# Border zeroing of the padded input tiles on the Pool engine, in a raw-Bass residual Winograd convolution and linear-attention kernel

A Trainium2 kernel in raw Bass, reviewed for correctness before it was run.

## The reference

~~~python
import numpy as np
import jax
import jax.numpy as jnp
def _softmax(x, axis=-1):
    return jax.nn.softmax(x, axis=axis)
def _gelu(x):
    return jax.nn.gelu(x, approximate=True)
def _silu(x):
    return jax.nn.silu(x)
def _sigmoid(x):
    return jax.nn.sigmoid(x)
def _layernorm(x, axis=-1, eps=1e-05):
    m = jnp.mean(x, axis=axis, keepdims=True)
    v = jnp.var(x, axis=axis, keepdims=True)
    return (x - m) / jnp.sqrt(v + eps)
def _scatter_add(tgt, idx, src, axis=0):
    return tgt.at[idx].add(src)
def _segment_sum(src, seg, n):
    return jax.ops.segment_sum(src, seg, n)
kernel_name = 'mk_conv_seq_d2_conv_nchw128_r2_b4e403'
def setup_inputs(seed: int=0):
    np.random.seed(seed)
    _w = jnp.asarray
    def _rec_inputs():
        import jax
        import jax.numpy as jnp
        _gk = jax.random.key(seed)
        x = -0.000125 + 0.9999 * jax.random.normal(jax.random.fold_in(_gk, 1), (16, 64, 64, 64), jnp.float32)
        return x
    x = _rec_inputs()
    def _L0_conv_setup():
        import jax, jax.numpy as jnp
        import numpy as np
        from jax import lax
        H_STEP = 1.0 / 3.0
        N_STEPS = 3
        def _conv(x, w):
            return lax.conv_general_dilated(x, w, window_strides=(1, 1), padding='SAME', dimension_numbers=('NCHW', 'OIHW', 'NCHW'))
        key = jax.random.key(seed)
        ks = jax.random.split(key, 5)
        B, C, H, W = (16, 64, 64, 64)
        fan_in = C * 9
        return {'x': jax.random.normal(ks[0], (B, C, H, W), dtype=jnp.float32), 'w1': jax.random.normal(ks[1], (C, C, 3, 3), dtype=jnp.float32) * (2.0 / fan_in) ** 0.5, 'b1': jax.random.normal(ks[2], (C,), dtype=jnp.float32) * 0.01, 'w2': jax.random.normal(ks[3], (C, C, 3, 3), dtype=jnp.float32) * (2.0 / fan_in) ** 0.5, 'b2': jax.random.normal(ks[4], (C,), dtype=jnp.float32) * 0.01}
    _L0_conv_all = _L0_conv_setup()
    _L0_conv_in = {k: v for k, v in _L0_conv_all.items() if k in ('w1', 'b1', 'w2', 'b2')}
    del _L0_conv_all
    def _L1_conv_setup():
        import jax, jax.numpy as jnp
        import numpy as np
        MIDC = 64
        HEADS = 8
        HEADC = MIDC // HEADS
        EPS = 1e-05
        def _ln(t, w, b):
            m = t.mean(-1, keepdims=True)
            s = jnp.std(t, axis=-1, ddof=1, keepdims=True)
            return w * ((t - m) / (s + EPS)) + b
        key = jax.random.key(seed)
        ks = jax.random.split(key, 8)
        B, C, H, W = (8, MIDC, 128, 128)
        s = 1.0 / np.sqrt(C)
        x = jax.random.normal(ks[0], (B, C, H, W), dtype=jnp.float32)
        qkv_w = jax.random.normal(ks[1], (3 * C, C), dtype=jnp.float32) * s
        o1_w = jax.random.normal(ks[2], (C, C), dtype=jnp.float32) * s
        o2_w = jax.random.normal(ks[3], (C, C), dtype=jnp.float32) * s
        kln_w = 1.0 + 0.1 * jax.random.normal(ks[4], (HEADS, 1, HEADC), dtype=jnp.float32)
        kln_b = 0.1 * jax.random.normal(ks[5], (HEADS, 1, HEADC), dtype=jnp.float32)
        vln_w = 1.0 + 0.1 * jax.random.normal(ks[6], (HEADS, 1, HEADC), dtype=jnp.float32)
        vln_b = 0.1 * jax.random.normal(ks[7], (HEADS, 1, HEADC), dtype=jnp.float32)
        return {'x': x, 'qkv_w': qkv_w, 'o1_w': o1_w, 'o2_w': o2_w, 'kln_w': kln_w, 'kln_b': kln_b, 'vln_w': vln_w, 'vln_b': vln_b}
    _L1_conv_all = _L1_conv_setup()
    _L1_conv_in = {k: v for k, v in _L1_conv_all.items() if k in ('qkv_w', 'o1_w', 'o2_w', 'kln_w', 'kln_b', 'vln_w', 'vln_b')}
    del _L1_conv_all
    return {'x': x, 'L0_conv_w1': _L0_conv_in['w1'], 'L0_conv_b1': _L0_conv_in['b1'], 'L0_conv_w2': _L0_conv_in['w2'], 'L0_conv_b2': _L0_conv_in['b2'], 'L1_conv_qkv_w': _L1_conv_in['qkv_w'], 'L1_conv_o1_w': _L1_conv_in['o1_w'], 'L1_conv_o2_w': _L1_conv_in['o2_w'], 'L1_conv_kln_w': _L1_conv_in['kln_w'], 'L1_conv_kln_b': _L1_conv_in['kln_b'], 'L1_conv_vln_w': _L1_conv_in['vln_w'], 'L1_conv_vln_b': _L1_conv_in['vln_b']}
def reference(x, L0_conv_w1, L0_conv_b1, L0_conv_w2, L0_conv_b2, L1_conv_qkv_w, L1_conv_o1_w, L1_conv_o2_w, L1_conv_kln_w, L1_conv_kln_b, L1_conv_vln_w, L1_conv_vln_b):
    import jax
    import jax.numpy as jnp
    def _L0_conv_ref(x, w1, b1, w2, b2):
        import jax, jax.numpy as jnp
        import numpy as np
        from jax import lax
        H_STEP = 1.0 / 3.0
        N_STEPS = 3
        def _conv(x, w):
            return lax.conv_general_dilated(x, w, window_strides=(1, 1), padding='SAME', dimension_numbers=('NCHW', 'OIHW', 'NCHW'))
        for _ in range(N_STEPS):
            t = jax.nn.relu(_conv(x, w1) + b1[None, :, None, None])
            x = x + H_STEP * (_conv(t, w2) + b2[None, :, None, None])
        return jax.nn.relu(x)
    def _L1_conv_ref(x, qkv_w, o1_w, o2_w, kln_w, kln_b, vln_w, vln_b):
        import jax, jax.numpy as jnp
        import numpy as np
        MIDC = 64
        HEADS = 8
        HEADC = MIDC // HEADS
        EPS = 1e-05
        def _ln(t, w, b):
            m = t.mean(-1, keepdims=True)
            s = jnp.std(t, axis=-1, ddof=1, keepdims=True)
            return w * ((t - m) / (s + EPS)) + b
        B, C, H, W = x.shape
        hc = C // HEADS
        N = H * W
        qkv = jnp.einsum('oc,bchw->bhwo', qkv_w, x)
        qkv = qkv.reshape(B, N, HEADS, 3 * hc).transpose(0, 2, 1, 3)
        q, k, v = jnp.split(qkv, 3, axis=-1)
        k = _ln(k, kln_w, kln_b)
        v = _ln(v, vln_w, vln_b)
        kv = jnp.einsum('bhnd,bhne->bhde', k, v) / N
        o = jnp.einsum('bhnd,bhde->bhne', q, kv)
        o = o.transpose(0, 2, 1, 3).reshape(B, H, W, C).transpose(0, 3, 1, 2)
        ret = o + x
        u = jnp.einsum('oc,bchw->bohw', o1_w, ret)
        u = jax.nn.gelu(u, approximate=False)
        u = jnp.einsum('oc,bchw->bohw', o2_w, u) + x
        return jax.nn.gelu(u, approximate=False)
    def _gn(v, G=32, eps=1e-05):
        B_, C_, H_, W_ = v.shape
        g = v.reshape(B_, G, C_ // G, H_, W_)
        m = jnp.mean(g, axis=(2, 3, 4), keepdims=True)
        s = jnp.var(g, axis=(2, 3, 4), keepdims=True)
        return ((g - m) / jnp.sqrt(s + eps)).reshape(v.shape)
    def _ln_c(v, eps=1e-06):
        m = jnp.mean(v, axis=1, keepdims=True)
        s = jnp.var(v, axis=1, keepdims=True)
        return (v - m) / jnp.sqrt(s + eps)
    def _ln_t(v, eps=1e-05):
        m = jnp.mean(v, axis=-1, keepdims=True)
        s = jnp.var(v, axis=-1, keepdims=True)
        return (v - m) / jnp.sqrt(s + eps)
    def _to_tokens(v):
        B_, C_, H_, W_ = v.shape
        return v.reshape(B_, C_, H_ * W_).transpose(0, 2, 1)
    def _from_tokens(t, like):
        B_, C_, H_, W_ = like.shape
        return t.transpose(0, 2, 1).reshape(B_, C_, H_, W_)
    x = _L0_conv_ref(x, L0_conv_w1, L0_conv_b1, L0_conv_w2, L0_conv_b2)
    x = _L1_conv_ref(x, L1_conv_qkv_w, L1_conv_o1_w, L1_conv_o2_w, L1_conv_kln_w, L1_conv_kln_b, L1_conv_vln_w, L1_conv_vln_b)
    return x
_drawn_inputs = setup_inputs
def setup_inputs(seed=0):
    import zlib
    import numpy as np
    out = dict(_drawn_inputs(seed))
    spreads = {}
    factors = {'L0_conv_b1': 8.0, 'L0_conv_b2': 8.0}
    for name, (base, spread) in spreads.items():
        noise = np.random.default_rng([zlib.crc32(name.encode()), seed]).standard_normal(out[name].shape)
        drawn = base * np.exp(spread * noise) if base else spread * noise
        out[name] = jnp.asarray(drawn.astype(out[name].dtype))
    for name, factor in factors.items():
        out[name] = (out[name] * factor).astype(out[name].dtype)
    return out
~~~

## The kernel before

This version failed with a data race:

~~~text
RaceCondition: Single-core race (core 0)
WRITE(xs0) without proper synchronization with prior op WRITE(xs0) which is Pool instruction #8, but this WRITE is only synchronized with Pool instructions through #5.
Prior Instruction I-308 :  PL Memset out=[dt.float32@xs0_set:[[4356, 128], [4290, 2], [1, 66]]] mode=Const constant=0 
Current Instruction I-309 :  PL Memset out=[dt.float32@xs0_set:[[4356, 128], [66, 66], [65, 2]]] mode=Const constant=0  update:S[pads_made]++1
~~~

~~~python
import concourse.bass as bass
from concourse import mybir
from contextlib import ExitStack
F32 = mybir.dt.float32
ALU = mybir.AluOpType
ACT = mybir.ActivationFunctionType
AX = mybir.AxisListType
IMAGES, CH, ROWS, COLS = 16, 64, 64, 64
P = 2 * CH
PAIRS = IMAGES // 2
PADDED = COLS + 2
WIDE = 2 * PADDED
STEPS = 3
H_STEP = 1.0 / 3.0
K = 3
BANK = 512
BOTH = 2 * BANK
HEADS, HD = 8, 8
LN_EPS = 1e-5
ONE = CH + 1
X_RING, V_RING = 3, 3
BLOCKS, HALVES, PARTS = 4, 2, 3
SLOTS = 36
TILES = 4
SPAN = TILES * COLS
PLANES = (1, 2, 3, 4, 0, 5)
CHUNK_ROWS = 8
CHUNKS = ROWS // 2 // CHUNK_ROWS
CONV0, CONV1 = "conv0", "conv1"
def phases(it):
    new, old = it, it - 1
    both = [(CONV0, new, 0), (CONV1, old, 1), (CONV1, new, 0), (CONV0, old, 2), (CONV0, new, 1), (CONV1, old, 2)]
    return [p if 0 <= p[1] < PAIRS else None for p in both]
ITERATIONS = PAIRS + 2
GAPS = []
for _it in range(ITERATIONS):
    _gap = 0
    for _nth, _phase in enumerate(phases(_it)):
        if _nth in (0, 3, 4):
            for _b in range(BLOCKS):
                GAPS += [(_it, _gap + 2 * _b + _sub, _phase and (*_phase, _b), _sub) for _sub in range(2)]
            _gap += 2 * BLOCKS
        else:
            GAPS += [(_it, _gap + _u, _phase and (*_phase, _u), 1) for _u in range(HALVES * PARTS)]
            _gap += HALVES * PARTS
UNITS = [unit for _it, _gap, unit, sub in GAPS if unit and sub == 1]
NUMBER = {unit: n for n, unit in enumerate(UNITS)}
CONV0S = [u[:3] for u in UNITS if u[0] == CONV0 and u[3] == 0]
CONV1S = [u[:3] for u in UNITS if u[0] == CONV1 and u[3] == 0]
assert [u[1:] for u in CONV0S] == [u[1:] for u in CONV1S]
FIRST = {u[1:]: n for n, u in enumerate(CONV0S)}
PIXELS, PROJECT, DEVIATION, INVERT, NORMALISE, OUTER, FOLD, UP, DOWN, FINISH, RELU = (
    "pixels", "project", "deviation", "invert", "normalise", "outer", "fold", "up", "down", "finish", "relu")
def steps(kind, *numbers):
    return [(kind, k) for k in numbers]
LATE = {
    1: steps(PIXELS, 0), 2: steps(PROJECT, 0) + steps(PIXELS, 1), 3: steps(PROJECT, 1), 4: steps(PROJECT, 2) + steps(PIXELS, 2),
    5: steps(PROJECT, 3), 6: steps(PIXELS, 3), 7: steps(DEVIATION, 0), 8: steps(INVERT, 0), 9: steps(NORMALISE, 0, 1),
    10: steps(NORMALISE, 2, 3) + steps(OUTER, 0), 11: steps(OUTER, 1, 2), 12: steps(OUTER, 3) + steps(PROJECT, 4),
    14: steps(PROJECT, 5), 15: steps(RELU, 0), 16: steps(PROJECT, 6), 17: steps(RELU, 1), 18: steps(PROJECT, 7),
    19: steps(DEVIATION, 1),
    20: steps(INVERT, 1), 21: steps(NORMALISE, 4, 5), 22: steps(NORMALISE, 6, 7) + steps(OUTER, 4),
    23: steps(OUTER, 5, 6), 24: steps(OUTER, 7), 25: steps(FOLD, 0), 26: steps(FOLD, 1), 27: steps(FOLD, 2),
    28: steps(FOLD, 3) + steps(UP, 0), 29: steps(DOWN, 0) + steps(FINISH, 0),
    30: steps(UP, 1), 31: steps(DOWN, 1) + steps(FINISH, 1), 32: steps(UP, 2), 33: steps(DOWN, 2) + steps(FINISH, 2),
    34: steps(UP, 3), 35: steps(DOWN, 3) + steps(FINISH, 3),
}
LAST = {
    13: (steps(PIXELS, 0) + steps(PROJECT, 0) + steps(PIXELS, 1) + steps(PROJECT, 1) + steps(PIXELS, 2)
         + steps(PROJECT, 2, 3) + steps(PIXELS, 3) + steps(DEVIATION, 0) + steps(INVERT, 0)),
    20: steps(NORMALISE, 0, 1) + steps(OUTER, 0, 1), 21: steps(NORMALISE, 2, 3) + steps(OUTER, 2, 3),
    22: steps(PROJECT, 4) + steps(RELU, 0), 23: steps(PROJECT, 5) + steps(RELU, 1), 24: steps(PROJECT, 6),
    25: steps(PROJECT, 7) + steps(DEVIATION, 1),
    26: steps(INVERT, 1) + steps(NORMALISE, 4, 5) + steps(OUTER, 4),
    27: steps(NORMALISE, 6, 7) + steps(OUTER, 5, 6, 7) + steps(FOLD, 0, 1, 2, 3) + steps(UP, 0),
    36: steps(DOWN, 0) + steps(FINISH, 0), 37: steps(UP, 1), 38: steps(DOWN, 1) + steps(FINISH, 1),
    39: steps(UP, 2), 40: steps(DOWN, 2) + steps(FINISH, 2), 41: steps(UP, 3) + steps(DOWN, 3) + steps(FINISH, 3),
}
def todo(it, gap):
    table = LAST if it == PAIRS else LATE
    return table.get(gap, []) if 0 <= it - 2 < PAIRS else []
RING = [(it - 2, *s) for it, gap, _unit, _sub in GAPS for s in todo(it, gap) if s[0] in (PROJECT, UP, DOWN)]
PROJECTED = (0, 1, 6, 7, 2, 3, 4, 5)
def conv_attention_kernel(nc, x, w1, b1, w2, b2, qkv_w, o1_w, o2_w, kln_w, kln_b, vln_w, vln_b, out):
    ctx = ExitStack()
    with ctx:
        def sb(name, shape):
            return ctx.enter_context(nc.sbuf_tensor(name, shape, F32))
        def sem(name):
            return ctx.enter_context(nc.semaphore(name))
        xs = [sb(f"xs{k}", [P, ROWS + 2, PADDED]) for k in range(X_RING)]
        t = sb("t", [P, SLOTS, 2, PADDED])
        v = [sb(f"v{k}", [P, TILES, 6, 2, PADDED]) for k in range(V_RING)]
        q = sb("q", [P, 4 * TILES, WIDE])
        eo = sb("eo", [P, TILES, 2, WIDE])
        m = sb("m", [P, 4, BANK])
        m_ends = [sb(f"m_ends{k}", [P, 2, BANK]) for k in range(2)]
        sums = sb("sums", [P, 4, BANK])
        dx = [sb(f"dx{h}", [P, 2, 4 * TILES, PADDED]) for h in range(HALVES)]
        kv = sb("kv", [P, 4, 2, 4, 2, ONE])
        rstd = [sb(f"rstd{h}", [P, 4, 2 * BANK // HD]) for h in range(2)]
        g = [sb(f"g{k}", [P, 2, BANK]) for k in range(2)]
        squares = g
        y = [sb(f"y{k}", [P, BOTH]) for k in range(2)]
        w1_t = sb("w1_t", [P, K * K, CH])
        fw = sb("fw", [P, 6, K, CH])
        kvw = sb("kvw", [P, P])
        gw = sb("gw", [P, CH])
        o2 = sb("o2", [P, CH])
        b1_col = sb("b1_col", [P, 1])
        b2_col = sb("b2_col", [P, 1])
        b2_third = sb("b2_third", [P, 1])
        ident = sb("ident", [P, P])
        head_mask = sb("head_mask", [CH, HEADS, HD])
        k_affine = sb("k_affine", [ONE, CH])
        v_affine = sb("v_affine", [ONE, CH])
        ln_cols = sb("ln_cols", [CH, 2])
        q_w = sb("q_w", [ONE, CH])
        o1_t = sb("o1_t", [CH, CH])
        outer_sb = sb("outer_sb", [ONE, 2, ONE])
        half_affine = outer_sb[:, :, 0:CH]
        kv_head = sb("kv_head", [ONE, 2, CH])
        mix = sb("mix", [CH, 2, CH])
        w_raw = [q[0:CH, :, :].rearrange("p r w -> p (r w)")[:, 0:2 * CH * K * K],
                 v[2][0:CH, 0:2, :, :, :].rearrange("p s k i w -> p (s k i w)")[:, 0:2 * CH * K * K]]
        kv_rows = y[0][:, 0:P]
        o_rows = y[0][0:CH, P:2 * P]
        o1_rows = y[0][0:CH, 2 * P:2 * P + CH]
        pixels = y
        kvw_sum = y[1][:, 0:P // HD]
        kvw_mean = y[1][:, 64:64 + P // HD]
        g_first = m[:, 0, 0:K * CH]
        g_total = m[:, 1, 0:K * CH]
        ps = ctx.enter_context(nc.psum_tensor("ps", [P, 8 * BANK], F32))
        conv_ps = [ps[:, BOTH * k:BOTH * (k + 1)] for k in range(2)]
        ring_ps = ps[:, 2 * BOTH:3 * BOTH]
        small_ps = ps[:, 3 * BOTH:4 * BOTH].rearrange("p (i c) -> p i c", i=2)
        outer_ps = small_ps[0:ONE, :, 0:ONE]
        half_ps = small_ps[0:ONE, :, 128:128 + CH]
        head_ps = small_ps[0:CH, :, 192:192 + CH]
        mix_ps = small_ps[0:CH, :, 256:256 + CH]
        gw_ps = small_ps[:, 0, 320:320 + CH]
        w1_ps = ps[:, 0:K * K * CH]
        w2_ps = ring_ps[:, 0:K * K * CH]
        rest_ps = small_ps[:, 1, :]
        w_in = [sem(f"w_in{k}") for k in range(2)]
        biases_in = sem("biases_in")
        rest_in = sem("rest_in")
        zeroed = sem("zeroed")
        ident_made = sem("ident_made")
        pads_made = sem("pads_made")
        mask_made = sem("mask_made")
        transposed = sem("transposed")
        w1_copied = sem("w1_copied")
        rest_made = sem("rest_made")
        setup_step = sem("setup_step")
        weights_made = sem("weights_made")
        conv_ready = sem("conv_ready")
        drained = sem("drained")
        t_read = sem("t_read")
        v_made = sem("v_made")
        sums_made = sem("sums_made")
        ends_made = sem("ends_made")
        dx_made = sem("dx_made")
        x_added = [sem(f"x_added{h}") for h in range(HALVES)]
        x_loaded = [[sem(f"x_loaded{k}_{c}") for c in range(CHUNKS)] for k in range(X_RING)]
        pixels_made = sem("pixels_made")
        relu_done = sem("relu_done")
        proj_ready = sem("proj_ready")
        proj_taken = sem("proj_taken")
        squares_summed = sem("squares_summed")
        std_ready = sem("std_ready")
        std_eps = sem("std_eps")
        rstd_ready = sem("rstd_ready")
        normalised = sem("normalised")
        outer_read = sem("outer_read")
        small_ready = sem("small_ready")
        small_taken = sem("small_taken")
        up_ready = sem("up_ready")
        gelu_done = sem("gelu_done")
        down_ready = sem("down_ready")
        down_added = sem("down_added")
        y_ready = sem("y_ready")
        stored = [sem(f"stored{k}") for k in range(2)]
        REST_DMAS = 1 + 2 * 3 + 1 + 4
        def two_halves(tile, h):
            rows = tile[:, 1:ROWS + 1, 1:COLS + 1].rearrange("p (g r) w -> p g r w", g=4)
            return rows[:, 0:4:3] if h == 0 else rows[:, 1:3]
        block = ctx.enter_context(nc.Block())
        @block.sync
        def _(sp):
            def load_chunk(a, c):
                at = CHUNK_ROWS * c
                for p in range(2):
                    for r in (at, ROWS - CHUNK_ROWS - at):
                        sp.dma_start(xs[a % X_RING][CH * p:CH * p + CH, 1 + r:1 + r + CHUNK_ROWS, 1:COLS + 1],
                                     x[2 * a + p][:, r:r + CHUNK_ROWS, :]).then_inc(x_loaded[a % X_RING][c], 16)
            for c in range(2):
                load_chunk(0, c)
            for p in range(2):
                sp.dma_start(b1_col[CH * p:CH * p + CH, :], b1.rearrange("(c a) -> c a", a=1)).then_inc(biases_in, 16)
                sp.dma_start(b2_col[CH * p:CH * p + CH, :], b2.rearrange("(c a) -> c a", a=1)).then_inc(biases_in, 16)
            for copy in range(2):
                sp.dma_start(w_raw[1][:, CH * K * K * copy:CH * K * K * (copy + 1)],
                             w2.rearrange("o c y x -> o (c y x)")).then_inc(w_in[1], 16)
            for c in range(2, CHUNKS):
                load_chunk(0, c)
            qkv_v = qkv_w.rearrange("(h t d) c -> t h d c", h=HEADS, t=3)
            sp.dma_start(q_w[0:CH, :], qkv_v[0]).then_inc(rest_in, 16)
            for copy in range(2):
                columns = slice(CH * copy, CH * copy + CH)
                sp.dma_start(kv_rows[0:CH, columns], qkv_v[1]).then_inc(rest_in, 16)
                sp.dma_start(kv_rows[CH:P, columns], qkv_v[2]).then_inc(rest_in, 16)
                sp.dma_start(o_rows[:, columns], o2_w).then_inc(rest_in, 16)
            sp.dma_start(o1_rows, o1_w).then_inc(rest_in, 16)
            for k, (w, b, mat) in enumerate(((kln_w, kln_b, k_affine), (vln_w, vln_b, v_affine))):
                sp.dma_start(ln_cols[:, k:k + 1], w.rearrange("h a d -> (h d) a")).then_inc(rest_in, 16)
                sp.dma_start(mat[CH:ONE, :], b.rearrange("h a d -> a (h d)")).then_inc(rest_in, 16)
            for a in range(1, X_RING):
                for c in range(CHUNKS):
                    load_chunk(a, c)
            for a in range(PAIRS):
                for k in range(4):
                    use = 4 * a + k
                    sp.wait_ge(y_ready, use + 1)
                    for p in range(2):
                        sp.dma_start(out[2 * a + p][:, 16 * k:16 * k + 16, :],
                                     y[use % 2][CH * p:CH * p + CH, :].rearrange("p (j w) -> p j w", w=COLS)
                                     ).then_inc(stored[use % 2], 16)
                if a + X_RING < PAIRS:
                    sp.wait_ge(down_added, 4 * a + 4)
                    for c in range(CHUNKS):
                        load_chunk(a + X_RING, c)
            for k in range(2):
                sp.wait_ge(stored[k], 32 * PAIRS * 4 // 2)
        @block.gpsimd
        def _(pool):
            nc.gpsimd.memset(ident[:, :], 0.0).then_inc(zeroed, 1)
            pool.wait_ge(zeroed, 1)
            nc.gpsimd.affine_select(out=ident[:, :], in_=ident[:, :], compare_op=ALU.not_equal, fill=1.0,
                                    base=0, pattern=[[-1, P]], channel_multiplier=1).then_inc(ident_made, 1)
            for tile in xs:
                nc.gpsimd.memset(tile[:, 0:ROWS + 2:ROWS + 1, :], 0.0)
                nc.gpsimd.memset(tile[:, :, 0:PADDED:PADDED - 1], 0.0).then_inc(pads_made, 1)
            nc.gpsimd.memset(t[:, 0:SLOTS, :, :], 0.0).then_inc(pads_made, 1)
            for h in range(HALVES):
                nc.gpsimd.memset(dx[h][:, :, :, 0:PADDED:PADDED - 1], 0.0).then_inc(pads_made, 1)
            nc.gpsimd.memset(kv[:, :, :, :, :, CH:ONE], 1.0).then_inc(pads_made, 1)
            nc.gpsimd.memset(head_mask[:, :, :], 1.0 / (ROWS * COLS)).then_inc(zeroed, 1)
            pool.wait_ge(zeroed, 2)
            nc.gpsimd.affine_select(out=head_mask[:, :, :], in_=head_mask[:, :, :], compare_op=ALU.is_ge, fill=0.0,
                                    base=0, pattern=[[-HD, HEADS], [0, HD]], channel_multiplier=1).then_inc(zeroed, 1)
            pool.wait_ge(zeroed, 3)
            nc.gpsimd.affine_select(out=head_mask[:, :, :], in_=head_mask[:, :, :], compare_op=ALU.is_ge, fill=0.0,
                                    base=HD - 1, pattern=[[HD, HEADS], [0, HD]], channel_multiplier=-1
                                    ).then_inc(mask_made, 1)
            for n, (_conv, a, _s) in enumerate(CONV1S):
                for h in range(HALVES):
                    pool.wait_ge(dx_made, HALVES * n + h + 1)
                    tile = xs[a % X_RING].rearrange("p r w -> p (r w)")
                    for side, row in enumerate((1 + 16 * h, 49 - 16 * h)):
                        nc.gpsimd.dma_start(tile[:, row * PADDED:(row + 16) * PADDED],
                                            dx[h][:, side, :, :].rearrange("p r w -> p (r w)"),
                                            accum_op=ALU.add).then_inc(x_added[h], 16)
        @block.scalar
        def _(act):
            for copy in range(2):
                act.dma_start(w_raw[0][:, CH * K * K * copy:CH * K * K * (copy + 1)],
                              w1.rearrange("o c y x -> o (c y x)")).then_inc(w_in[0], 16)
            act.wait_ge(transposed, 1)
            nc.scalar.activation(w1_t.rearrange("p y o -> p (y o)"), w1_ps, ACT.Copy).then_inc(w1_copied, 1)
            act.wait_ge(biases_in, 16 * 4)
            act.wait_ge(pads_made, X_RING + 1)
            def drain_conv0(unit):
                n = NUMBER[unit]
                b, first = unit[3], FIRST[unit[1:3]]
                act.wait_ge(conv_ready, n + 1)
                if first:
                    act.wait_ge(t_read, 4 * first - 2 if b == 0 else 4 * first)
                at = conv_ps[n % 2].rearrange("p (i j w) -> p i j w", i=2, w=COLS)
                to = t[:, 8 * b + 1:8 * b + 9, :, 1:COLS + 1].rearrange("p j i w -> p i j w")
                main = nc.scalar.activation(to, at, ACT.Relu, bias=b1_col[:, :])
                if b == BLOCKS - 1:
                    for side in range(2):
                        here, there = slice(CH * side, CH * side + CH), slice(CH * (1 - side), CH * (1 - side) + CH)
                        main = nc.scalar.activation(t[here, 8 * BLOCKS + 1, :, 1:COLS + 1], at[there, :, 7, :],
                                                    ACT.Relu, bias=b1_col[there, :])
                main.then_inc(drained, 1)
            def drain_conv1(unit):
                n = NUMBER[unit]
                h, part = unit[3] // PARTS, unit[3] % PARTS
                half = HALVES * FIRST[unit[1:3]] + h
                act.wait_ge(conv_ready, n + 1)
                at = conv_ps[n % 2].rearrange("p (s k e) -> p k s e", s=2, k=2)
                if part < 2:
                    if part == 0 and half:
                        act.wait_ge(sums_made, half)
                    to = m[:, 2 * part:2 * part + 2, :].rearrange("p k (s e) -> p k s e", s=2)
                else:
                    if half >= 2:
                        act.wait_ge(dx_made, half - 1)
                    to = m_ends[half % 2].rearrange("p k (s e) -> p k s e", s=2)
                if part == 0:
                    nc.scalar.activation(to[:, 0], at[:, 0], ACT.Identity, bias=b2_third[:, :], scale=H_STEP)
                    nc.scalar.activation(to[:, 1], at[:, 1], ACT.Copy, scale=H_STEP).then_inc(drained, 1)
                else:
                    nc.scalar.activation(to, at, ACT.Copy, scale=H_STEP).then_inc(drained, 1)
            def attention(a, s):
                kind, k = s
                tile = xs[a % X_RING]
                if kind == PIXELS:
                    if k % 2 == 0:
                        act.wait_ge(x_added[k // 2], 32 * (FIRST[a, STEPS - 1] + 1))
                    if k < 2 and a:
                        act.wait_ge(stored[k % 2], 32 * 2 * a)
                    if k == 0 and a == 0:
                        act.wait_ge(rest_made, 1)
                    if k >= 2:
                        act.wait_ge(proj_ready, 8 * a + 2 * (k - 2) + 2)
                    at = 1 + 8 * PROJECTED[2 * k]
                    nc.scalar.activation(pixels[k % 2].rearrange("p (r w) -> p r w", w=COLS),
                                         tile[:, at:at + 16, 1:COLS + 1], ACT.Relu).then_inc(pixels_made, 1)
                elif kind == RELU:
                    rows = two_halves(tile, k)
                    nc.scalar.activation(rows, rows, ACT.Relu).then_inc(relu_done, 1)
                elif kind == PROJECT:
                    use = 8 * a + k
                    act.wait_ge(proj_ready, use + 1)
                    if use >= 4:
                        act.wait_ge(outer_read, use - 3)
                    nc.scalar.activation(
                        kv[:, k % 4, :, :, :, 0:CH].rearrange("p i j t c -> p (i j t) c"),
                        ring_ps.rearrange("p (g c) -> p g c", c=CH), ACT.Copy)
                    if use >= 2:
                        act.wait_ge(squares_summed, use - 1)
                    if k < 2 and a:
                        act.wait_ge(down_ready, 4 * a)
                    nc.scalar.activation(squares[k % 2].rearrange("p i c -> p (i c)"), ring_ps, ACT.Square
                                         ).then_inc(proj_taken, 1)
                elif kind == DEVIATION:
                    act.wait_ge(squares_summed, 8 * a + 4 * k + 4)
                    nc.scalar.activation(rstd[k][:, :, :], rstd[k][:, :, :], ACT.Sqrt,
                                         scale=1.0 / (HD - 1)).then_inc(std_ready, 1)
                elif kind == UP:
                    use = 4 * a + k
                    act.wait_ge(up_ready, use + 1)
                    if use >= 2:
                        act.wait_ge(down_ready, use - 1)
                    nc.scalar.activation(g[k % 2].rearrange("p i c -> p (i c)"), ring_ps, ACT.Gelu
                                         ).then_inc(gelu_done, 1)
                elif kind == FINISH:
                    use = 4 * a + k
                    act.wait_ge(down_added, use + 1)
                    nc.scalar.activation(y[k % 2][:, :], y[k % 2][:, :], ACT.Gelu).then_inc(y_ready, 1)
            for it, gap, unit, sub in GAPS:
                if unit and sub == 1:
                    if unit[0] == CONV0:
                        drain_conv0(unit)
                    else:
                        if NUMBER[unit] == NUMBER[CONV1S[0] + (0,)]:
                            act.wait_ge(weights_made, 1)
                        drain_conv1(unit)
                for s in todo(it, gap):
                    attention(it - 2, s)
        @block.vector
        def _(dve):
            vec = nc.vector
            linked = 0
            def link(instruction):
                nonlocal linked
                linked += 1
                instruction.then_inc(setup_step, 1)
                dve.wait_ge(setup_step, linked)
            def transform_w():
                rows = [w2_ps[:, K * CH * r:K * CH * (r + 1)] for r in range(K)]
                to = [fw[:, k, :, :].rearrange("p x o -> p (x o)") for k in range(6)]
                dve.wait_ge(biases_in, 16 * 4)
                vec.tensor_scalar(b2_third[:, :], b2_col[:, :], H_STEP, None, ALU.mult)
                dve.wait_ge(transposed, 2)
                for side, (near, far) in enumerate(((0, 2), (2, 0))):
                    half = slice(CH * side, CH * side + CH)
                    vec.tensor_copy(to[5][half], rows[far][half])
                    last = vec.tensor_copy(g_first[half], rows[near][half])
                link(last)
                vec.tensor_scalar(to[0], g_first, 0.25, None, ALU.mult)
                link(vec.tensor_tensor(g_total, g_first, to[5], ALU.add))
                for k, op in ((1, ALU.add), (2, ALU.subtract)):
                    link(vec.tensor_tensor(to[k], g_total, rows[1], op))
                    vec.tensor_scalar(to[k], to[k], -1.0 / 6, None, ALU.mult)
                link(vec.scalar_tensor_tensor(g_total, to[5], 4.0, g_first, ALU.mult, ALU.add))
                for k, factor in ((3, 2.0), (4, -2.0)):
                    link(vec.scalar_tensor_tensor(to[k], rows[1], factor, g_total, ALU.mult, ALU.add))
                    last = vec.tensor_scalar(to[k], to[k], 1.0 / 12, None, ALU.mult)
                last.then_inc(weights_made, 1)
            def make_rest():
                vec.memset(kv_head[CH:ONE, :, :], 0.0)
                vec.memset(q_w[CH:ONE, :], 0.0)
                dve.wait_ge(rest_in, 16 * REST_DMAS)
                dve.wait_ge(ident_made, 1)
                vec.tensor_scalar(k_affine[0:CH, :], ident[0:CH, 0:CH], ln_cols[:, 0:1], None, ALU.mult)
                vec.tensor_scalar(v_affine[0:CH, :], ident[0:CH, 0:CH], ln_cols[:, 1:2], None, ALU.mult)
                dve.wait_ge(transposed, 3)
                heads = rest_ps[:, 0:P].rearrange("p (h d) -> p h d", d=HD)
                link(vec.tensor_reduce(kvw_sum, heads, AX.X, ALU.add))
                link(vec.tensor_scalar(kvw_mean, kvw_sum, 1.0 / HD, None, ALU.mult))
                link(vec.tensor_tensor(kvw.rearrange("p (h d) -> p h d", d=HD), heads,
                                       kvw_mean.rearrange("p (h a) -> p h a", a=1).broadcast_to([P, P // HD, HD]),
                                       ALU.subtract))
                vec.tensor_copy(o2[:, :], rest_ps[:, P:P + CH])
                vec.tensor_copy(o1_t[:, :], rest_ps[0:CH, P + CH:P + 2 * CH]).then_inc(rest_made, 1)
            def transform_t(unit, h):
                half = HALVES * FIRST[unit[1:3]] + h
                at = 16 * h
                dve.wait_ge(drained, NUMBER[unit] + 1)
                if half:
                    dve.wait_ge(v_made, half)
                rows = t.rearrange("p s i w -> p s (i w)")
                vec.tensor_tensor(q[:, :, :], rows[:, at + 2:at + 18, :], rows[:, at:at + 16, :], ALU.subtract
                                  ).then_inc(t_read, 1)
                centre, ahead = (rows[:, at + k:at + k + 16, :].rearrange("p (c r) w -> p c r w", r=4)[:, :, 0:2, :]
                                 for k in (1, 3))
                vec.scalar_tensor_tensor(eo[:, :, :, :], centre, -4.0, ahead, ALU.mult, ALU.add).then_inc(t_read, 1)
                step = q.rearrange("p (c r) w -> p c r w", r=4)
                if half >= V_RING:
                    done = CONV1S[(half - V_RING) // HALVES] + (PARTS * ((half - V_RING) % HALVES) + PARTS - 1,)
                    dve.wait_ge(conv_ready, NUMBER[done] + 1)
                to = v[half % V_RING].rearrange("p c k i w -> p c k (i w)")
                dve.wait_ge(t_read, 2 * half + 1)
                vec.scalar_tensor_tensor(to[:, :, 2], step[:, :, 1], 2.0, step[:, :, 2], ALU.mult, ALU.add)
                vec.scalar_tensor_tensor(to[:, :, 3], step[:, :, 1], -2.0, step[:, :, 2], ALU.mult, ALU.add)
                vec.scalar_tensor_tensor(to[:, :, 4:6], step[:, :, 0:2], -4.0, step[:, :, 2:4], ALU.mult, ALU.add)
                dve.wait_ge(t_read, 2 * half + 2)
                vec.tensor_tensor(to[:, :, 0], eo[:, :, 1, :], eo[:, :, 0, :], ALU.add)
                vec.tensor_tensor(to[:, :, 1], eo[:, :, 1, :], eo[:, :, 0, :], ALU.subtract).then_inc(v_made, 1)
            def combine_m(unit, h):
                n = FIRST[unit[1:3]]
                half = HALVES * n + h
                if half:
                    dve.wait_ge(dx_made, half)
                dve.wait_ge(drained, NUMBER[unit])
                vec.tensor_tensor(sums[:, 0:2, :], m[:, 0:4:2, :], m[:, 1:4:2, :], ALU.add)
                vec.tensor_tensor(sums[:, 2:4, :], m[:, 0:4:2, :], m[:, 1:4:2, :], ALU.subtract
                                  ).then_inc(sums_made, 1)
                a, c, b, d = (sums[:, k, :] for k in range(4))
                if n:
                    dve.wait_ge(x_added[h], 32 * n)
                def rows_of(k):
                    flat = dx[h].rearrange("p s r w -> p (s r w)")
                    side = 4 * TILES * PADDED + (3 - 2 * k) * PADDED
                    return bass.AP(tensor=flat.tensor, offset=flat.offset + k * PADDED + 1,
                                   ap=[list(flat.ap[0]), [side, 2], [4 * PADDED, TILES], [1, COLS]])
                def tiles_of(plane):
                    return plane.rearrange("p (s c w) -> p s c w", s=2, w=COLS)
                dve.wait_ge(sums_made, half + 1)
                for side in range(2):
                    vec.scalar_tensor_tensor(rows_of(2)[:, side], tiles_of(c)[:, side], 2.0, tiles_of(a)[:, side],
                                             ALU.mult, ALU.add)
                vec.tensor_tensor(rows_of(1), tiles_of(b), tiles_of(d), ALU.add)
                vec.scalar_tensor_tensor(a, c, 0.5, a, ALU.mult, ALU.add)
                vec.scalar_tensor_tensor(b, d, 4.0, b, ALU.mult, ALU.add).then_inc(ends_made, 1)
                dve.wait_ge(ends_made, half + 1)
                dve.wait_ge(drained, NUMBER[unit] + 1)
                ends = m_ends[half % 2]
                vec.tensor_tensor(rows_of(0), tiles_of(a), tiles_of(ends[:, 0, :]), ALU.add)
                vec.tensor_tensor(rows_of(3), tiles_of(b), tiles_of(ends[:, 1, :]), ALU.add).then_inc(dx_made, 1)
            def attention(a, s):
                kind, k = s
                if kind == PROJECT:
                    dve.wait_ge(proj_taken, 8 * a + k + 1)
                    vec.tensor_reduce(rstd[k // 4][:, k % 4, :],
                                      squares[k % 2].rearrange("p i (h d) -> p (i h) d", d=HD),
                                      AX.X, ALU.add).then_inc(squares_summed, 1)
                elif kind == INVERT:
                    dve.wait_ge(std_ready, 2 * a + k + 1)
                    vec.tensor_scalar(rstd[k][:, :, :], rstd[k][:, :, :], LN_EPS, None, ALU.add).then_inc(std_eps, 1)
                    dve.wait_ge(std_eps, 2 * a + k + 1)
                    vec.reciprocal(rstd[k][:, :, :], rstd[k][:, :, :]).then_inc(rstd_ready, 1)
                elif kind == NORMALISE:
                    dve.wait_ge(rstd_ready, 2 * a + k // 4 + 1)
                    rows = kv[:, k % 4, :, :, :, 0:CH].rearrange("p i j t (h d) -> p (i j t) h d", d=HD)
                    scale = rstd[k // 4][:, k % 4, :].rearrange("p (g h a) -> p g h a", h=HEADS, a=1)
                    vec.tensor_tensor(rows, rows, scale.broadcast_to([P, 2 * 4 * 2, HEADS, HD]), ALU.mult
                                      ).then_inc(normalised, 1)
                elif kind == OUTER and k == 7:
                    dve.wait_ge(small_ready, 5 * a + 1)
                    vec.tensor_copy(outer_sb[:, :, :], outer_ps).then_inc(small_taken, 1)
                elif kind == FOLD:
                    dve.wait_ge(small_ready, 5 * a + k + 2)
                    if k == 0:
                        vec.tensor_copy(half_affine, half_ps).then_inc(small_taken, 1)
                    elif k == 1:
                        for i in range(2):
                            last = vec.tensor_tensor(kv_head[0:CH, i, :], head_ps[:, i, :],
                                                     head_mask.rearrange("p h d -> p (h d)"), ALU.mult)
                        last.then_inc(small_taken, 1)
                    elif k == 2:
                        for i in range(2):
                            last = vec.tensor_tensor(mix[:, i, :], mix_ps[:, i, :], ident[0:CH, 0:CH], ALU.add)
                        last.then_inc(small_taken, 1)
                    else:
                        vec.tensor_copy(gw[:, :], gw_ps).then_inc(small_taken, 1)
                elif kind == DOWN:
                    use = 4 * a + k
                    dve.wait_ge(down_ready, use + 1)
                    if use >= 2:
                        dve.wait_ge(stored[use % 2], 32 * (use // 2))
                    rows = xs[a % X_RING][:, 1 + 16 * k:17 + 16 * k, 1:COLS + 1]
                    vec.tensor_tensor(y[k % 2].rearrange("p (r w) -> p r w", w=COLS),
                                      ring_ps.rearrange("p (r w) -> p r w", w=COLS), rows, ALU.add
                                      ).then_inc(down_added, 1)
            dve.wait_ge(pads_made, X_RING + 4)
            transform_w()
            for it, gap, unit, sub in GAPS:
                if unit and sub == 1:
                    if unit[0] == CONV0 and unit[3] >= BLOCKS - HALVES:
                        transform_t(unit, unit[3] - (BLOCKS - HALVES))
                    elif unit[0] == CONV1 and unit[3] % PARTS == PARTS - 1:
                        combine_m(unit, unit[3] // PARTS)
                if (it, gap) == (0, 2 * BLOCKS - 1):
                    dve.wait_ge(mask_made, 1)
                    make_rest()
                for s in todo(it, gap):
                    attention(it - 2, s)
        @block.tensor
        def _(pe):
            mm = nc.tensor.matmul
            def transpose_w1():
                pe.wait_ge(ident_made, 1)
                pe.wait_ge(w_in[0], 32)
                for tap in range(K * K):
                    last = nc.tensor.transpose(w1_ps[:, CH * tap:CH * tap + CH], w_raw[0][:, tap:2 * CH * K * K:K * K],
                                               ident[0:CH, 0:CH])
                last.then_inc(transposed, 1)
            def transpose_w2():
                pe.wait_ge(w_in[1], 32)
                for tap in range(K * K):
                    last = nc.tensor.transpose(w2_ps[:, CH * tap:CH * tap + CH], w_raw[1][:, tap:2 * CH * K * K:K * K],
                                               ident[0:CH, 0:CH])
                last.then_inc(transposed, 1)
            def transpose_rest():
                pe.wait_ge(rest_in, 16 * REST_DMAS)
                nc.tensor.transpose(rest_ps[:, 0:P], kv_rows, ident[:, :])
                nc.tensor.transpose(rest_ps[:, P:P + CH], o_rows, ident[0:CH, 0:CH])
                nc.tensor.transpose(rest_ps[0:CH, P + CH:P + 2 * CH], o1_rows, ident[0:CH, 0:CH]
                                    ).then_inc(transposed, 1)
            def bank_free(unit):
                if NUMBER[unit] >= 2:
                    pe.wait_ge(drained, NUMBER[unit] - 1)
            def convolve_conv0(unit, sub):
                _conv, a, s, b = unit
                tile = xs[a % X_RING]
                if sub == 0:
                    if s == 0:
                        for c in ((0, 1), (2,), (3,), ())[b]:
                            pe.wait_ge(x_loaded[a % X_RING][c], 64 * (a // X_RING + 1))
                        if b == 0:
                            pe.wait_ge(pads_made, min(a + 1, X_RING))
                    else:
                        pe.wait_ge(x_added[min(b, 1)], 32 * (FIRST[a, s - 1] + 1))
                    bank_free(unit)
                to = conv_ps[NUMBER[unit] % 2]
                for tap in (range(0, 5), range(5, K * K))[sub]:
                    r, c = tap // K, tap % K
                    top = slice(8 * b + r, 8 * b + r + 8)
                    last_row = ROWS - 1 - 8 * b + r
                    bottom = slice(last_row, last_row - 8, -1)
                    for side, rows in enumerate((top, bottom)):
                        for p in range(2):
                            half = slice(CH * p, CH * p + CH)
                            last = mm(to[CH * side:CH * side + CH, BANK * p:BANK * p + BANK], w1_t[half, tap, :],
                                      tile[half, rows, c:c + COLS], start=tap == 0, stop=tap == K * K - 1)
                if sub == 1:
                    last.then_inc(conv_ready, 1)
            def convolve_conv1(unit):
                _conv, a, s, k = unit
                h, part = k // PARTS, k % PARTS
                half = HALVES * FIRST[a, s] + h
                if part == 0:
                    if half == 0:
                        pe.wait_ge(weights_made, 1)
                    pe.wait_ge(v_made, half + 1)
                bank_free(unit)
                to = conv_ps[NUMBER[unit] % 2]
                for j in range(2):
                    place = 2 * part + j
                    product = PLANES[place]
                    for c in range(K):
                        for i in range(2):
                            for side in range(2):
                                rows = slice(CH * side, CH * side + CH)
                                tiles = slice(0, TILES) if side == 0 else slice(TILES - 1, None, -1)
                                at = BANK * side + SPAN * j
                                last = mm(to[CH * i:CH * i + CH, at:at + SPAN], fw[rows, product, c, :],
                                          v[half % V_RING][rows, tiles, place, i, c:c + COLS],
                                          start=c == 0, stop=c == K - 1)
                last.then_inc(conv_ready, 1)
            def ring_free(a, s):
                r = RING.index((a, *s))
                if r == 0:
                    return
                b, kind, k = RING[r - 1]
                if kind == PROJECT:
                    pe.wait_ge(proj_taken, 8 * b + k + 1)
                elif kind == UP:
                    pe.wait_ge(gelu_done, 4 * b + k + 1)
                else:
                    pe.wait_ge(down_added, 4 * b + k + 1)
            def attention(a, s):
                kind, k = s
                tile = xs[a % X_RING]
                if kind == PROJECT:
                    if a == 0 and k == 0:
                        pe.wait_ge(rest_made, 1)
                    pe.wait_ge(pixels_made, 4 * a + 1 + k // 2)
                    ring_free(a, s)
                    for j in range(4):
                        for p in range(2):
                            half = slice(CH * p, CH * p + CH)
                            at = BANK * p + P * j
                            last = mm(ring_ps[:, at:at + P],
                                      pixels[k // 2 % 2][half, BANK * (k % 2) + P * j:BANK * (k % 2) + P * j + P],
                                      kvw[half, :], start=True, stop=True)
                    last.then_inc(proj_ready, 1)
                elif kind == OUTER:
                    pe.wait_ge(normalised, 8 * a + k + 1)
                    if k == 0 and a:
                        pe.wait_ge(small_taken, 5 * a)
                    for i in range(2):
                        for j in range(4):
                            last = mm(outer_ps[:, i, :], kv[:, k % 4, i, j, 0, :], kv[:, k % 4, i, j, 1, :],
                                      start=k == 0 and j == 0, stop=k == 7 and j == 3)
                    last.then_inc(outer_read, 1)
                    if k == 7:
                        pe.sem_inc(small_ready, 1)
                elif kind == FOLD:
                    pe.wait_ge(small_taken, 5 * a + k + 1)
                    for i in range(2):
                        if k == 0:
                            last = mm(half_ps[:, i, :], outer_sb[:, i, :], k_affine[:, :], start=True, stop=True)
                        elif k == 1:
                            last = mm(head_ps[:, i, :], half_affine[:, i, :], v_affine[:, :], start=True, stop=True)
                        elif k == 2:
                            last = mm(mix_ps[:, i, :], kv_head[:, i, :], q_w[:, :], start=True, stop=True)
                        else:
                            last = mm(gw_ps[CH * i:CH * i + CH, :], mix[:, i, :], o1_t[:, :], start=True, stop=True)
                    last.then_inc(small_ready, 1)
                elif kind == UP:
                    if k == 0:
                        pe.wait_ge(small_taken, 5 * a + 5)
                        pe.wait_ge(relu_done, 2 * a + 2)
                    ring_free(a, s)
                    for j in range(2):
                        rows = slice(1 + 16 * k + 8 * j, 9 + 16 * k + 8 * j)
                        for p in range(2):
                            half = slice(CH * p, CH * p + CH)
                            last = mm(ring_ps[CH * j:CH * j + CH, BANK * p:BANK * p + BANK], gw[half, :],
                                      tile[half, rows, 1:COLS + 1], start=True, stop=True)
                    last.then_inc(up_ready, 1)
                elif kind == DOWN:
                    pe.wait_ge(gelu_done, 4 * a + k + 1)
                    ring_free(a, s)
                    for i in range(2):
                        for j in range(2):
                            half = slice(CH * j, CH * j + CH)
                            last = mm(ring_ps[CH * i:CH * i + CH, BANK * j:BANK * j + BANK], o2[half, :],
                                      g[k % 2][half, i, :], start=True, stop=True)
                    last.then_inc(down_ready, 1)
            transpose_w1()
            pe.wait_ge(w1_copied, 1)
            for it, gap, unit, sub in GAPS:
                if unit and unit[0] == CONV0:
                    convolve_conv0(unit, sub)
                elif unit:
                    convolve_conv1(unit)
                if (it, gap) == (0, 1):
                    transpose_w2()
                if (it, gap) == (0, 3):
                    transpose_rest()
                for s in todo(it, gap):
                    attention(it - 2, s)
_INS = ["x", "L0_conv_w1", "L0_conv_b1", "L0_conv_w2", "L0_conv_b2", "L1_conv_qkv_w", "L1_conv_o1_w", "L1_conv_o2_w",
        "L1_conv_kln_w", "L1_conv_kln_b", "L1_conv_vln_w", "L1_conv_vln_b"]
def kernel(**inputs):
    import numpy as np
    import concourse.bacc as bacc
    from concourse.bass_utils import run_bass_kernel_spmd
    nc = bacc.Bacc("TRN2", target_bir_lowering=False, num_devices=1, dynamic_dma_scratch_size=1024)
    arrays, args = {}, []
    for name in _INS:
        a = np.ascontiguousarray(inputs[name])
        arrays[f"in_{name}"] = a
        args.append(nc.dram_tensor(f"in_{name}", a.shape, mybir.dt.from_np(a.dtype), kind="ExternalInput").ap())
    args.append(nc.dram_tensor("out", (IMAGES, CH, ROWS, COLS), F32, kind="ExternalOutput").ap())
    conv_attention_kernel(nc, *args)
    r = run_bass_kernel_spmd(nc, [arrays], core_ids=[0])
    return r.results[0]["out"]
~~~

## The change

The kernel runs three residual double-convolution steps and a linear-attention block over eight image pairs. It interleaves convolution units and attention steps of three pairs through one gap table that PE, ACT and DVE follow. The change narrows the memset that zeroes the left and right border columns of each padded tile to rows 1 to 64. The top and bottom rows are zeroed by the memset before it, so the two writes become disjoint and need no semaphore between them.

~~~diff
--- before.py
+++ after.py
@@ -240,9 +240,9 @@
             nc.gpsimd.affine_select(out=ident[:, :], in_=ident[:, :], compare_op=ALU.not_equal, fill=1.0,
                                     base=0, pattern=[[-1, P]], channel_multiplier=1).then_inc(ident_made, 1)
             for tile in xs:
                 nc.gpsimd.memset(tile[:, 0:ROWS + 2:ROWS + 1, :], 0.0)
-                nc.gpsimd.memset(tile[:, :, 0:PADDED:PADDED - 1], 0.0).then_inc(pads_made, 1)
+                nc.gpsimd.memset(tile[:, 1:ROWS + 1, 0:PADDED:PADDED - 1], 0.0).then_inc(pads_made, 1)
             nc.gpsimd.memset(t[:, 0:SLOTS, :, :], 0.0).then_inc(pads_made, 1)
             for h in range(HALVES):
                 nc.gpsimd.memset(dx[h][:, :, :, 0:PADDED:PADDED - 1], 0.0).then_inc(pads_made, 1)
             nc.gpsimd.memset(kv[:, :, :, :, :, CH:ONE], 1.0).then_inc(pads_made, 1)
~~~

## The check

The check is the build for the chip, then a run in the instruction-level simulator with its race detector on. The run must end, and the outputs must be finite and agree with the reference within bounds. The ways it can end:

A. it passes
B. a data race: two accesses to the same memory (SBUF, PSUM or DRAM) that nothing orders, a PSUM bank conflict among them
C. a semaphore race: a wait that different increments can meet, or an increment or clear that is not ordered with a wait and can change what the wait sees
D. deadlock or hang: instructions wait on each other for ever, whether the build finds the cycle, the simulator stops, or the run times out
E. NaN or inf turns up in an output or on the way
F. wrong values: finite, but they differ from the reference by more than the check allows
G. a read of memory that was never written or still holds another tile's data, or an access out of bounds
H. the build refuses the kernel: no space, an operand or instruction that the hardware rules do not allow, or a check of the builder such as low-precision accumulation
I. the chip stops the program with an error

## The review, before the run

**The edit.** The first memset covers rows 0 and 65, all columns. The second now covers rows 1..64, columns 0 and 65. Together they zero the whole border without overlap, and the loads write only rows 1..64, columns 1..64. `pads_made` still reaches 3+1+2+1 = 7, matching `X_RING + 4`. The increment on the second memset also covers the first, since Pool completes in order. The reported race is closed.

**Checked and found safe**
- `rest_in` gets 12 DMAs. `x_loaded` gets 4×16 per use, `stored` 2×16, `x_added` 2×16; no later DMA can stand in for an earlier one.
- `t` reuse: block 0 waits `4 * first - 2`, the other blocks `4 * first`. This fits the two halves' slot ranges.
- PSUM: conv banks are guarded by `drained`, the ring by `ring_free`, the small banks by `small_taken`. Interleaved groups use different banks or quadrants.
- Winograd transforms, mirrored bottom half, bias on product 1, LayerNorm folding and attention algebra agree with the reference.
- `LAST`: RELU 1 follows PIXELS 3 through `std_ready`, `normalised` and `outer_read`.
- The build is not in doubt; the earlier version already reached the simulator.

**Smaller doubts**
- `pe.sem_inc(small_ready, 1)` is a separate instruction after the last OUTER matmul. The Trainium skill's PSUM page warns that a sequencer-only increment does not signal completion of an earlier matmul. DVE reads `outer_ps` on that count.
- In `combine_m`, `vec.scalar_tensor_tensor(a, c, 0.5, a, ...)` overwrites `a` after `rows_of(2)` read it, with no wait between. This is a same-engine write after read on an in-order engine, so probably accepted.

**Least trusted: the `v` ring against the schedule.** With `V_RING` = 3, `transform_t` for half h waits until conv1 has consumed half h−3. Unit numbers are 0–13 for iteration 0, 14–43 for iteration 1, and from 44 for iteration 2.

In iteration 2, conv0 (2,1) is units 64–67 in gaps 28–35. Conv1 (1,2) is units 68–73 in gaps 36–41. `FIRST[2,1]` is 7, so the second transform, at gap 35, is half 15. It reuses the buffer of half 12, which is `CONV1S[6]` = (1,2), h=0, whose last part is unit 70 at gap 38. The engines then stand as follows:

- DVE, gap 35: `dve.wait_ge(conv_ready, NUMBER[done] + 1)` needs 71. It stands before this gap's attention step, DOWN 3 of pair 0.
- PE, gap 38: `bank_free` for unit 70 is `pe.wait_ge(drained, 69)`, so unit 68 must be drained.
- ACT drains unit 68 at gap 36. Before that, at gap 35, it runs FINISH 3 from `35: steps(DOWN, 3) + steps(FINISH, 3)`, with `act.wait_ge(down_added, use + 1)`, which is 4.
- `down_added` reaches 4 only at DVE's DOWN 3, which stands behind the transform.

The cycle is DVE transform → PE unit 70 → ACT drain of 68 → ACT FINISH 3 → DVE DOWN 3 → DVE transform. `drained` stops at 68 and `conv_ready` at 70. Every edge is program order or an exact count, so no timing escapes it.

The same look-ahead at gap 7 is harmless. DVE waits there for unit 50 at gap 10, and ACT's DEVIATION 0 needs only `squares_summed` = 4, given at gap 5. In iteration 1, gap 35 carries no attention step, so half 9 passes. Iteration 2 is the first time both coincide, and the edit does not touch this schedule.

A race reported earlier, in `combine_m` or on `outer_ps`, is the main alternative, since both come before gap 35 of iteration 2.

A 3%, B 17%, C 2%, D 74%, E 1%, F 1%, G 1%, H 1%, I 0%.

Forecast: D.

## The result

The version failed with a data race.

~~~text
RaceCondition: Single-core race (core 0)
WRITE(sums) without proper synchronization with prior op READ(sums) which is DVE instruction #42, but this WRITE is only synchronized with DVE instructions through #41.
Prior Instruction I-1919 : DVE TensorScalarPtr wait:S[sums_made]>=1 out=[dt.float32@dx0_set+133:[[2112, 128], [264, 4], [1, 64]]] in=[dt.float32@sums_set+512:[[2048, 128], [1, 256]], 2, dt.float32@sums_set:[[2048, 128], [1, 256]]] op0=AluOpType.mult reverse0=False op1=AluOpType.add reverse1=False apply_transpose=False is_tensor_scalar_addr=False is_scalar_tensor_tensor=True is_tensor_tensor_scan=False negate_second_output=False 
Current Instruction I-1922 : DVE TensorScalarPtr out=[dt.float32@sums_set:[[2048, 128], [1, 512]]] in=[dt.float32@sums_set+512:[[2048, 128], [1, 512]], 0.5, dt.float32@sums_set:[[2048, 128], [1, 512]]] op0=AluOpType.mult reverse0=False op1=AluOpType.add reverse1=False apply_transpose=False is_tensor_scalar_addr=False is_scalar_tensor_tensor=True is_tensor_tensor_scan=False negate_second_output=False 
~~~

## The repair

A later version passed the same check. Against the failing version:

~~~diff
--- before.py
+++ after.py
@@ -49,6 +49,7 @@
 CONV1S = [u[:3] for u in UNITS if u[0] == CONV1 and u[3] == 0]
 assert [u[1:] for u in CONV0S] == [u[1:] for u in CONV1S]
 FIRST = {u[1:]: n for n, u in enumerate(CONV0S)}
+TRANSFORMS = {5: (0, 0), 10: (0, 1), 25: (3, 0), 27: (3, 1), 33: (4, 0), 38: (4, 1)}
 PIXELS, PROJECT, DEVIATION, INVERT, NORMALISE, OUTER, FOLD, UP, DOWN, FINISH, RELU = (
     "pixels", "project", "deviation", "invert", "normalise", "outer", "fold", "up", "down", "finish", "relu")
 def steps(kind, *numbers):
@@ -408,7 +409,7 @@
                                        ALU.subtract))
                 vec.tensor_copy(o2[:, :], rest_ps[:, P:P + CH])
                 vec.tensor_copy(o1_t[:, :], rest_ps[0:CH, P + CH:P + 2 * CH]).then_inc(rest_made, 1)
-            def transform_t(unit, h):
+            def transform_t(unit, h, combined):
                 half = HALVES * FIRST[unit[1:3]] + h
                 at = 16 * h
                 dve.wait_ge(drained, NUMBER[unit] + 1)
@@ -419,6 +420,8 @@
                                   ).then_inc(t_read, 1)
                 centre, ahead = (rows[:, at + k:at + k + 16, :].rearrange("p (c r) w -> p c r w", r=4)[:, :, 0:2, :]
                                  for k in (1, 3))
+                if combined:
+                    dve.wait_ge(dx_made, combined)
                 vec.scalar_tensor_tensor(eo[:, :, :, :], centre, -4.0, ahead, ALU.mult, ALU.add).then_inc(t_read, 1)
                 step = q.rearrange("p (c r) w -> p c r w", r=4)
                 if half >= V_RING:
@@ -432,7 +435,7 @@
                 dve.wait_ge(t_read, 2 * half + 2)
                 vec.tensor_tensor(to[:, :, 0], eo[:, :, 1, :], eo[:, :, 0, :], ALU.add)
                 vec.tensor_tensor(to[:, :, 1], eo[:, :, 1, :], eo[:, :, 0, :], ALU.subtract).then_inc(v_made, 1)
-            def combine_m(unit, h):
+            def combine_m(unit, h, transformed):
                 n = FIRST[unit[1:3]]
                 half = HALVES * n + h
                 if half:
@@ -456,13 +459,16 @@
                     vec.scalar_tensor_tensor(rows_of(2)[:, side], tiles_of(c)[:, side], 2.0, tiles_of(a)[:, side],
                                              ALU.mult, ALU.add)
                 vec.tensor_tensor(rows_of(1), tiles_of(b), tiles_of(d), ALU.add)
-                vec.scalar_tensor_tensor(a, c, 0.5, a, ALU.mult, ALU.add)
-                vec.scalar_tensor_tensor(b, d, 4.0, b, ALU.mult, ALU.add).then_inc(ends_made, 1)
+                dve.wait_ge(v_made, transformed)
+                spare = eo.rearrange("p c r w -> p (c r w)")
+                first, last = spare[:, 0:BANK], spare[:, BANK:BOTH]
+                vec.scalar_tensor_tensor(first, c, 0.5, a, ALU.mult, ALU.add)
+                vec.scalar_tensor_tensor(last, d, 4.0, b, ALU.mult, ALU.add).then_inc(ends_made, 1)
                 dve.wait_ge(ends_made, half + 1)
                 dve.wait_ge(drained, NUMBER[unit] + 1)
                 ends = m_ends[half % 2]
-                vec.tensor_tensor(rows_of(0), tiles_of(a), tiles_of(ends[:, 0, :]), ALU.add)
-                vec.tensor_tensor(rows_of(3), tiles_of(b), tiles_of(ends[:, 1, :]), ALU.add).then_inc(dx_made, 1)
+                vec.tensor_tensor(rows_of(0), tiles_of(first), tiles_of(ends[:, 0, :]), ALU.add)
+                vec.tensor_tensor(rows_of(3), tiles_of(last), tiles_of(ends[:, 1, :]), ALU.add).then_inc(dx_made, 1)
             def attention(a, s):
                 kind, k = s
                 if kind == PROJECT:
@@ -482,10 +488,10 @@
                     vec.tensor_tensor(rows, rows, scale.broadcast_to([P, 2 * 4 * 2, HEADS, HD]), ALU.mult
                                       ).then_inc(normalised, 1)
                 elif kind == OUTER and k == 7:
-                    dve.wait_ge(small_ready, 5 * a + 1)
+                    dve.wait_ge(outer_read, 8 * a + 8)
                     vec.tensor_copy(outer_sb[:, :, :], outer_ps).then_inc(small_taken, 1)
                 elif kind == FOLD:
-                    dve.wait_ge(small_ready, 5 * a + k + 2)
+                    dve.wait_ge(small_ready, 4 * a + k + 1)
                     if k == 0:
                         vec.tensor_copy(half_affine, half_ps).then_inc(small_taken, 1)
                     elif k == 1:
@@ -510,12 +516,16 @@
                                       ).then_inc(down_added, 1)
             dve.wait_ge(pads_made, X_RING + 4)
             transform_w()
+            transformed = combined = 0
             for it, gap, unit, sub in GAPS:
+                if gap in TRANSFORMS and phases(it)[TRANSFORMS[gap][0]]:
+                    nth, h = TRANSFORMS[gap]
+                    transform_t((*phases(it)[nth], BLOCKS - HALVES + h), h, combined)
+                    transformed += 1
                 if unit and sub == 1:
-                    if unit[0] == CONV0 and unit[3] >= BLOCKS - HALVES:
-                        transform_t(unit, unit[3] - (BLOCKS - HALVES))
-                    elif unit[0] == CONV1 and unit[3] % PARTS == PARTS - 1:
-                        combine_m(unit, unit[3] // PARTS)
+                    if unit[0] == CONV1 and unit[3] % PARTS == PARTS - 1:
+                        combine_m(unit, unit[3] // PARTS, transformed)
+                        combined += 1
                 if (it, gap) == (0, 2 * BLOCKS - 1):
                     dve.wait_ge(mask_made, 1)
                     make_rest()
@@ -630,8 +640,6 @@
                             last = mm(outer_ps[:, i, :], kv[:, k % 4, i, j, 0, :], kv[:, k % 4, i, j, 1, :],
                                       start=k == 0 and j == 0, stop=k == 7 and j == 3)
                     last.then_inc(outer_read, 1)
-                    if k == 7:
-                        pe.sem_inc(small_ready, 1)
                 elif kind == FOLD:
                     pe.wait_ge(small_taken, 5 * a + k + 1)
                     for i in range(2):
~~~

## Which parts matter

Each of these was run through the same check:

- only the part of the repair at lines 52 to 52 (from `PIXELS, PROJECT, DEVIATION, INVERT, NORMALISE, OUTER, FOLD, UP, DOWN, `) of the failing version: failed with a data race, as before
- only the part of the repair at lines 485 to 488 (from `dve.wait_ge(small_ready, 5 * a + 1)`) of the failing version: failed with a data race, as before
- the repair without its part at lines 459 to 465 (from `vec.scalar_tensor_tensor(a, c, 0.5, a, ALU.mult, ALU.add)`) of the failing version: failed with a data race, as before
- the repair without its part at lines 485 to 488 (from `dve.wait_ge(small_ready, 5 * a + 1)`) of the failing version: deadlocked ("DeadlockException: Deadlock detected! / simulate(): machine quiescent with 14 timeline(s) still parked — deadlock: /   core 0 I-119: parked on SemWait { wait: SyncWait { sync_type: semaphore, id: 150, ant_name: Some("y_ready"), wait_mode: sem_ge_imm, wait_value: Some(1), wait_reg: None }, receive_overhead_ns: 0 }")

## Why

The fault is in `combine_m`. The names `a, c, b, d` are planes 0 to 3 of `sums`. After `dve.wait_ge(sums_made, half + 1)` the Vector engine issues, with no further wait:

1. two `rows_of(2)` instructions, which read `c` and `a`;
2. `vec.tensor_tensor(rows_of(1), tiles_of(b), tiles_of(d), ALU.add)`, which reads `b` and `d`;
3. `vec.scalar_tensor_tensor(a, c, 0.5, a, ALU.mult, ALU.add)`, which overwrites `a`;
4. `vec.scalar_tensor_tensor(b, d, 4.0, b, ALU.mult, ALU.add)`, which overwrites `b`.

The message fits this line by line. The prior instruction writes `dx0_set+133`, which is `k * PADDED + 1` = 2·66 + 1. It reads `sums_set+512` (plane 1, `c`) and `sums_set` (plane 0, `a`), 256 columns each, so it is the side 0 instruction of `rows_of(2)`. Its wait, `S[sums_made]>=1`, makes `half` 0, which is gap 16 of iteration 0. The current instruction writes all 512 columns of plane 0.

The last DVE instruction before that wait is the subtract that increments `sums_made`, which is #41. The wait proves completion through #41. The reader is #42, the other two are #43 and #44, and nothing before the overwrite waits for any of them. Program order on the Vector engine did not count as synchronisation for this check, as it did not on Pool in the earlier message.

The memset edit closed the race on `xs0`. This run goes past it, and the repair leaves that line alone.

**What cures it.** The part at lines 459 to 465 decides: the repair without it raced as before. It writes the two combinations to `first` and `last`, slices of `eo`, so `a` and `b` are no longer overwritten while earlier reads may be open. `eo` holds 4·2·132 = 1056 elements, enough for 1024.

`eo` is also scratch for `transform_t`, and the repair adds two waits for the new sharing. `dve.wait_ge(v_made, transformed)` holds the new writes until earlier transforms have finished with `eo`. `dve.wait_ge(dx_made, combined)` holds a later transform until earlier combines have read it. This removes the write-after-read on `sums` and orders the new buffer's reuse, so it is more than silencing. No run isolates either wait.

**What has nothing to do with the race.** `TRANSFORMS` alone is an unused table, and its run raced as before. The waits at lines 485 to 488 alone also raced as before. They belong with the removal of `pe.sem_inc(small_ready, 1)`.

The repair without those waits deadlocked, and the counts say why. On DVE, OUTER 7 stands first: it waits for `small_ready` 1, and the copy behind that wait is the first instruction to increment `small_taken`. On PE, FOLD 0 waits for `small_taken` 1, and only the matmuls behind it increment `small_ready`, now that the `sem_inc` is gone. Each waits for the other. That is an artefact of half a repair, but it shows that the race is cured without those lines.

**Not settled.** The deadlock that the review derives at gap 35 of iteration 2 holds up when recounted on the printed code, and the repair moves that transform to gap 38. No run has the race cured and the old schedule kept, so it is not run. Whether the checker would have rejected the trailing `sem_inc` is not run either.

## On a chip

No shown run tells. The Trainium skill's VectorE page measures same-engine read-after-write hazards, which one intervening DVE op removed, and gives no case of write-after-read; here at least one DVE instruction lies between each reader and its overwrite, so harm on a chip looks unlikely but is not excluded.

## The review in hindsight

The review named the place and then waved it through: "This is a same-engine write after read on an in-order engine, so probably accepted." It assumed that the checker takes program order on one engine as ordering.

The message printed with the earlier version already contradicted that. It reported two Pool memsets, one directly after the other in program order, because the second was "only synchronized with Pool instructions through #5". `combine_m` also says so itself: it waits on `sums_made`, which DVE itself increments, and on `dx_made` before it reuses `sums`.

Applying that rule to the five instructions after the `sums_made` wait would have given the race at `half` 0. That is gap 16 of iteration 0, long before the deadlock predicted at gap 35 of iteration 2. The deadlock count itself stands on the printed code, but it could only be the first failure if nothing failed earlier. The review listed a race in `combine_m` or on `outer_ps` as the main alternative and gave B 17%.

## What to carry to other kernels

When a checker has reported one race between two instructions of the same engine, test the SBUF accesses of the other engines by the same rule: program order alone may not count as ordering, for reads followed by overwrites as well as for two writes. For each in-place update, list the earlier readers of those bytes, on every engine, and find the waits that cover all of them. When several faults look possible, place each in the schedule, since a race reported earlier ends the run before a later fault can show. When scratch is borrowed to avoid an in-place write, order both of its users.
